# Windowed softmax attention and SiLU MLP, then linear attention, on images

A Trainium2 kernel in raw Bass, and a series of changes to it. Each change is traced through the code, then its result is given.

The kernel takes eight images of 128 channels by 32 by 32 tokens and handles each as two halves of 512 tokens. Every engine runs its own stream: a prologue, the first image unrolled, a `Fori(1, IMAGES - 1)` loop, the last image and an epilogue. SP loads inputs and spreads q and v into block layouts, Pool makes constants, reciprocal deviations and low parts, PE does transposes and matmuls into eight PSUM banks, ACT does exp, SiLU and high parts, and DVE does statistics, maxima and the remaining low parts. All cross-engine order comes from semaphores, whose wait values are constants or come from `n`, `of_parity`, `image` and `halves`, which compute them from the loop index.

## The inputs

The reference program's inputs, by name, type and shape:

~~~text
x: float32 [8, 128, 32, 32]
L0_conv_ln1_g: float32 [128]
L0_conv_ln1_b: float32 [128]
L0_conv_in_w: float32 [384, 128]
L0_conv_in_b: float32 [384]
L0_conv_out_w: float32 [128, 128]
L0_conv_out_b: float32 [128]
L0_conv_ln2_g: float32 [128]
L0_conv_ln2_b: float32 [128]
L0_conv_fc1_w: float32 [256, 128]
L0_conv_fc1_b: float32 [256]
L0_conv_fc2_w: float32 [128, 256]
L0_conv_fc2_b: float32 [128]
L1_conv_wq: float32 [64, 128]
L1_conv_bq: float32 [64]
L1_conv_wk: float32 [64, 128]
L1_conv_bk: float32 [64]
L1_conv_wv: float32 [64, 128]
L1_conv_bv: float32 [64]
L1_conv_wo: float32 [128, 64]
L1_conv_bo: float32 [128]
~~~

## The kernel

This version passes the check below. Parts that the changes do not touch are left out, as marked.

~~~python
from contextlib import ExitStack
import concourse.bass as bass
from concourse import mybir
F32 = mybir.dt.float32
F32R = mybir.dt.float32r
BF16 = mybir.dt.bfloat16
ACT = mybir.ActivationFunctionType
ALU = mybir.AluOpType
AXIS_X = mybir.AxisListType.X
IMAGES, C, SIDE = 8, 128, 32
WIN = 8
KEYS = WIN * WIN
TOKENS = SIDE * SIDE
HALF = TOKENS // 2
WH = HALF // KEYS
PAIRS = WH // 2
HEADS, DH = 8, 16
QUADS = 4
HIDDEN = 256
E = 64
EPS = 1e-5
SCORE_SCALE = DH ** -0.5
VB = DH + 1
Q_, K_, O_, F1_, F2_ = 0, 1, 2, 3, 5
class Loop:
    def __init__(self, eng, i):
        self.eng, self.i, self.kept = eng, i, {}
    def number(self, a, b):
        if isinstance(self.i, int):
            return a * self.i + b
        if (a, b) not in self.kept:
            self.kept[a, b] = self.eng.snap(self.i * a + b)
        return self.kept[a, b]
    def half(self, c):
        return Half(self, c)
    def halves(self, c):
        both = self.number(2, 2 * c + 2)
        return both + 1 if isinstance(self.i, int) and self.i + c == IMAGES - 1 else both
    def image(self, c, times=1):
        return self.number(times, times * (c + 1))
    def follows(self, c):
        return not isinstance(self.i, int) or self.i + c >= 0
class Half:
    tiles, cols, early = range(4), slice(0, HALF), False
    def __init__(self, loop, c):
        self.loop, self.c, self.par = loop, c, c % 2
    def n(self, back=0, times=1, less=0):
        return self.loop.number(2 * times, times * (self.c - back + 1) - less)
    def of_parity(self, back=0, times=1):
        return self.loop.number(times, times * ((self.c - back) // 2 + 1))
    def follows(self, back):
        return not isinstance(self.loop.i, int) or 2 * self.loop.i + self.c - back >= 0
    def first_image(self):
        return not self.follows(2)
    def second(self):
        return self.follows(1) and not self.follows(2)
class Part(Half):
    def __init__(self, loop, part):
        super().__init__(loop, 1)
        self.part, self.early = part, part == 0
        self.tiles, self.cols = range(2 * part, 2 * part + 2), slice(part * HALF // 2, (part + 1) * HALF // 2)
    def n(self, back=0, times=1, less=0):
        return times * (2 * IMAGES - back + (0 if back else self.part))
def build(nc, x, ln1_g, ln1_b, in_w, in_b, out_w, out_b, ln2_g, ln2_b, fc1_w, fc1_b, fc2_w, fc2_b,
          wq, bq, wk, bk, wv, bv, wo, bo, out):
    ctx = ExitStack()
    with ctx:
        def sb(name, shape, dt=F32):
            return ctx.enter_context(nc.sbuf_tensor(name, shape, dt))
        def sem(name):
            return ctx.enter_context(nc.semaphore(name))
        def sems(name, n):
            return [sem(f"{name}{k}") for k in range(n)]
# ... lines 74 to 144 left out
        def bank(name):
            return ctx.enter_context(nc.psum_tensor(name, [128, 512], F32))
        p_score = bank("p_score")
        p_scoreT = bank("p_scoreT")
        p_attn = bank("p_attn")
        p_a = [bank("p_a0"), bank("p_a1")]
        p_c = [bank("p_c0"), bank("p_c1")]
        p_d = bank("p_d")
        qkv_w_dma, w_dma, w_late_dma = sem("qkv_w_dma"), sem("w_dma"), sem("w_late_dma")
        ident_set, const_ready = sem("ident_set"), sem("const_ready")
        q_zero_set, v_const_set = sems("q_zero_set", 2), sem("v_const_set")
        wT_ready, wT_kept, bias_ready, bias_kept = sem("wT_ready"), sem("wT_kept"), sem("bias_ready"), sem("bias_kept")
        ob_kept, w_scaled, w_high, w_ready = sem("ob_kept"), sem("w_scaled"), sem("w_high"), sem("w_ready")
        x_dma, x_first_dma = sems("x_dma", 2), sems("x_first_dma", 2)
        x_res_set = sem("x_res_set")
        xT_ready, ln1_stats, ln1_mv, ln1_var, ln1_rstd, xn_tok_set = (
            sem("xT_ready"), sem("ln1_stats"), sem("ln1_mv"), sem("ln1_var"), sem("ln1_rstd"), sem("xn_tok_set"))
        xnT_ready, xn_high, xn_low, xn_full = sem("xnT_ready"), sem("xn_high"), sem("xn_low"), sem("xn_full")
        q_ready, q_high, q_low, k_ready, k_high, k_low = (
# ... lines 164 to 183 left out
        exp_table, silu_table = sem("exp_table"), sem("silu_table")
        pool_waits, pe_waits, dve_waits = sem("pool_waits"), sem("pe_waits"), sem("dve_waits")
        Q_HIGH_ELSEWHERE, Q_LOW_ELSEWHERE = 2, 1
        QKV_W_LOADS, W_LOADS, W_LATE_LOADS = 4, 12, 5
        def col(k, n=1, rows=128):
            return cols[0:rows, k:k + n]
        def in_windows(half, v):
            return half.rearrange("p (v win row c) -> p v win row c", v=2, win=4, row=WIN)[:, v]
        def in_rows(half, v):
            return half.rearrange("p (v row win c) -> p v win row c", v=2, row=WIN, win=4)[:, v]
        def c_banks(h):
            return p_a if h.early else p_c
        def x_of(h):
            return (x_first if h.first_image() else x_in)[:, h.par, :]
        def x_landed(h):
            return (x_first_dma[h.par], 16) if h.first_image() else (x_dma[h.par], h.of_parity(2, times=16))
        def norm_banks(h):
            return p_c if h.second() else p_a
        def images(eng, prologue, step_even, step_odd, epilogue):
            prologue(Loop(eng, 0))
            first, last = Loop(eng, 0), Loop(eng, IMAGES - 1)
            step_even(first, more=True, c=False)
            step_odd(first, more=True, d=False)
            with eng.Fori(1, IMAGES - 1) as i:
                body = Loop(eng, i)
                step_even(body, more=True, c=True)
                step_odd(body, more=True, d=True)
            step_even(last, more=False, c=True)
            step_odd(last, more=False, d=True)
            epilogue(last)
        block = ctx.enter_context(nc.Block())
        @block.sync
        def _(sp):
            def load(dst, src, done=w_dma):
                sp.dma_start(dst, src).then_inc(done, 16)
            def column(v, n=1):
                return v.rearrange("(n p) -> p n", n=n)
            x_rows = x.rearrange("b c (h row) win -> b h c (row win)", h=2)
            def load_x(h):
                src = x_rows[h.loop.number(1, h.c // 2), h.par]
                if h.follows(4):
                    sp.wait_ge(xT_ready, h.n(2))
                if h.follows(4):
                    sp.wait_ge(x_res_set, h.n(2))
                sp.dma_start(x_of(h), src).then_inc(x_landed(h)[0], 16)
            first = Loop(sp, 0)
            load_x(first.half(0))
            load(in_w_rows[:], in_w.rearrange("(n p) c -> p n c", n=3), qkv_w_dma)
            with nc.allow_non_contiguous_dma(reason="biases and gains, one element per partition"):
                load(col(B1), column(ln1_b), qkv_w_dma)
                load(col(G1), column(ln1_g), qkv_w_dma)
                load(col(INB, 3), column(in_b, 3), qkv_w_dma)
            load_x(first.half(1))
            load(out_w_rows[:], out_w)
# ... lines 238 to 247 left out
            def load_late():
# ... lines 249 to 253 left out
                load(kv_bias[:, E:2 * E], bass.AP(bv.tensor, 0, [[0, 128], [1, E]]), w_late_dma)
            def spread_first_q(h):
                sp.wait_ge(q_high, h.n())
                for j in range(2):
                    head_pair = slice(32 * j, 32 * j + 32)
                    sp.dma_start(qd_h[head_pair, h.par, j, :].bitcast(F32), q_h[head_pair, :].bitcast(F32)
                                 ).then_inc(q_high_dma, 16)
                sp.wait_ge(q_low, h.n())
                for j in range(3):
                    head_pair = slice(32 * j, 32 * j + 32)
                    sp.dma_start(qd_l[head_pair, h.par, j, :].bitcast(F32), q_l[head_pair, :].bitcast(F32)
                                 ).then_inc(q_low_dma, 16)
            def spread_q(h):
                sp.wait_ge(q_high, h.n())
                if h.follows(2):
                    sp.wait_ge(scoreT_ready[PAIRS - 1], h.n(2))
                for j in range(QUADS):
                    head_pair = slice(32 * j, 32 * j + 32)
                    sp.dma_start(qd_h[head_pair, h.par, j, :].bitcast(F32), q_h[head_pair, :].bitcast(F32)
                                 ).then_inc(q_high_dma, 16)
                sp.wait_ge(q_low, h.n())
                for j in range(QUADS):
                    head_pair = slice(32 * j, 32 * j + 32)
                    sp.dma_start(qd_l[head_pair, h.par, j, :].bitcast(F32), q_l[head_pair, :].bitcast(F32)
                                 ).then_inc(q_low_dma, 16)
            def spread_v(h):
                sp.wait_ge(v_kept, h.n())
                if h.follows(2):
                    sp.wait_ge(attn_ready[PAIRS - 1], h.n(2))
                slot = vd[:, h.par].rearrange("row (p win) a d j -> row p win a (d j)", win=2)
                for a in range(2):
# ... lines 285 to 287 left out
            def store(loop, c):
                for half in range(2):
                    dst = out.rearrange("b c (h row) win -> b h c (row win)", h=2)[loop.number(1, c), half]
                    sp.wait_ge(fin_kept[half], loop.image(c))
                    sp.dma_start(dst, out_sb[:, half, :]).then_inc(out_dma[half], 16)
            def prologue(loop):
                load_x(loop.half(2))
                sp.wait_ge(q_zero_set[0], 2)
                spread_first_q(loop.half(0))
                sp.wait_ge(v_const_set, 5)
                spread_v(loop.half(0))
                load_late()
                sp.wait_ge(q_zero_set[1], 2)
            def step_even(loop, more, c):
                if more and c:
# ... lines 303 to 312 left out
            def epilogue(loop):
                store(loop, 0)
                for half in range(2):
                    sp.wait_ge(out_dma[half], 16 * IMAGES)
            images(sp, prologue, step_even, step_odd, epilogue)
        @block.gpsimd
        def _(pool):
            pool.memset(ident[:], 0.0).then_inc(ident_set, 1)
            pool.wait_ge(ident_set, 1)
            pool.affine_select(out=ident[:], in_=ident[:], compare_op=ALU.not_equal, fill=1.0, base=0,
                               pattern=[[-1, 128]], channel_multiplier=1).then_inc(ident_set, 1)
            pool.wait_ge(ident_set, 2)
            pool.tensor_scalar(neg_ident[:], ident[:], -1.0, None, ALU.mult).then_inc(const_ready, 1)
            pool.memset(minus_half[:], -0.5).then_inc(const_ready, 1)
            pool.memset(vd[:], 0.0).then_inc(v_const_set, 1)
            pool.wait_ge(v_const_set, 1)
            def set_sum_columns(s):
                for a in range(2):
                    pool.memset(vd[64 * a:64 * a + 64, s, :, a, DH, :], 1.0).then_inc(v_const_set, 1)
            def waited():
                pool.sem_inc(pool_waits, 1)
            def residual(h):
                pool.wait_ge(*x_landed(h))
                if h.follows(2):
                    pool.wait_ge(y1_ready, h.n(2))
                waited()
                for v in range(2):
                    last = pool.tensor_scalar(in_windows(x_res[:, h.par, :], v), in_rows(x_of(h), v),
                                              out_b2[:, 0:1], None, ALU.add)
                last.then_inc(x_res_set, 1)
            def rstd(h, mv, mv_set, var_set, out_, out_set, read):
                pool.wait_ge(mv_set, h.n())
# ... lines 345 to 347 left out
                tiles = slice(h.tiles[0], h.tiles[-1] + 1)
                pool.tensor_scalar(out_[:, tiles], mv[:, tiles, 1], EPS, None, ALU.add).then_inc(var_set, 1)
                pool.wait_ge(var_set, h.n())
                pool.tensor_tensor(out_[:, tiles], out_[:, tiles], minus_half[:, tiles], ALU.pow).then_inc(out_set, 1)
            def k_low_block(h):
# ... lines 353 to 356 left out
                pool.tensor_scalar(kd_l[:, h.par, :, 0, :], k_l[:].bitcast(F32).rearrange("p (win k) -> p win k", k=KEYS),
                                   head_a[:, 0:1], None, ALU.mult).then_inc(kd_low[0], 1)
            def hidden_low(h, t):
                pool.wait_ge(hid_high[t], h.n())
# ... lines 361 to 365 left out
            def y2_low_part(h):
                pool.wait_ge(y2_high, h.n())
                pool.tensor_tensor(y2_l[:, h.par, h.cols], y2[:, h.cols], y2_h[:, h.par, h.cols].bitcast(F32), ALU.subtract
                                   ).then_inc(y2_low, 1)
            def rstd1_of(h):
                rstd(h, mv1, ln1_mv, ln1_var, rstd1, ln1_rstd, xn_tok_set)
            def rstd2_of(h):
                rstd(h, mv2, ln2_mv, ln2_var, rstd2, ln2_rstd, yn_tok_set)
            def qkv_weights_low():
                pool.wait_ge(w_high, 1)
                pool.tensor_tensor(wl[:, 0:2], w_full[:, 0:2], wh[:, 0:2].bitcast(F32), ALU.subtract).then_inc(w_ready, 1)
            def weights_low():
                pool.wait_ge(w_high, 2)
                pool.tensor_tensor(wl[:, 2:7], w_full[:, 2:7], wh[:, 2:7].bitcast(F32), ALU.subtract).then_inc(w_ready, 1)
            def spread_first_q(h):
                pool.wait_ge(q_zero_set[0], 2)
                pool.wait_ge(q_high, h.n())
                for j in range(2, QUADS):
                    head_pair = slice(32 * j, 32 * j + 32)
                    pool.dma_start(qd_h[head_pair, h.par, j, :].bitcast(F32), q_h[head_pair, :].bitcast(F32)
                                   ).then_inc(first_q_high_dma[j - 2], 16)
                pool.wait_ge(q_low, h.n())
                head_pair = slice(32 * (QUADS - 1), 32 * QUADS)
                pool.dma_start(qd_l[head_pair, h.par, QUADS - 1, :].bitcast(F32), q_l[head_pair, :].bitcast(F32)
                               ).then_inc(first_q_low_dma, 16)
            def prologue(loop):
                rstd1_of(loop.half(0))
                qkv_weights_low()
                pool.wait_ge(w_ready, 1)
                set_sum_columns(0)
                set_sum_columns(1)
                pool.wait_ge(v_const_set, 5)
                rstd1_of(loop.half(1))
                spread_first_q(loop.half(0))
                pool.memset(qd_h[:, 1].bitcast(F32), 0.0).then_inc(q_zero_set[1], 1)
                pool.memset(qd_l[:, 1].bitcast(F32), 0.0).then_inc(q_zero_set[1], 1)
            def step(loop, b, with_a, with_next, with_c, with_tail, with_last=False):
                a, next_a, c, tail = loop.half(b.c + 1), loop.half(b.c + 2), loop.half(b.c - 1), loop.half(b.c - 2)
                if with_tail:
                    y2_low_part(tail)
                if with_c:
                    rstd2_of(c)
                if with_c and not with_tail:
                    residual(b)
                if with_a and with_c:
                    residual(a)
                if with_a:
                    k_low_block(a)
                if with_next:
                    rstd1_of(next_a)
                if not with_c:
                    weights_low()
                    pool.wait_ge(ob_kept, 1)
                    residual(b)
                if with_c:
                    hidden_low(c, 0)
                if with_last:
                    rstd2_of(Part(loop, 0))
                if with_c:
                    hidden_low(c, 1)
            def step_even(loop, more, c):
                step(loop, loop.half(0), True, more, c, c)
            def step_odd(loop, more, d):
                step(loop, loop.half(1), more, more, True, d, not more)
# ... lines 430 to 437 left out
        def _(pe):
            def three_passes(dst, blocks, moving):
                passes = [(weight, moving_part) for (b_h, b_l), (m_h, m_l) in zip(blocks, moving)
                          for weight, moving_part in ((b_h, m_h), (b_h, m_l), (b_l, m_h))]
                for k, (weight, moving_part) in enumerate(passes):
                    last = pe.matmul(dst, weight, moving_part, start=k == 0, stop=k == len(passes) - 1)
                return last
            def weights(b):
                return wh[:, b, :], wl[:, b, :]
            def load_qkv_weights(other):
                pe.wait_ge(qkv_w_dma, 16 * QKV_W_LOADS)
                for k in range(3):
                    last = pe.transpose(p_score[:, C * k:C * k + C], in_w_rows[:, k, :], ident[:])
                last.then_inc(wT_ready, 1)
                a_transpose(other)
                pe.wait_ge(wT_kept, 1)
                for k in range(3):
                    last = pe.matmul(p_d[:, k:k + 1], wT[:, k, :], col(B1), start=True, stop=True)
                last.then_inc(bias_ready, 1)
            def load_weights():
                pe.wait_ge(w_dma, 16 * W_LOADS)
                pe.wait_ge(xn_tok_set, 2)
                pe.wait_ge(xn_full, 2)
                blocks = [out_w_rows[:]] + [fc1_rows[:, k, :] for k in range(2)] + \
                         [fc2_rows[:, 0:C], fc2_rows[:, C:2 * C]] + [kv_rows[:]]
                for k, weight in enumerate(blocks):
                    pe.transpose(p_c[k // 4][:, C * (k % 4):C * (k % 4) + C], weight, ident[:])
                pe.transpose(p_c[1][:, 2 * C:3 * C], wo_rows[:], ident[:]).then_inc(wT_ready, 1)
            def load_biases():
                pe.wait_ge(wT_kept, 2)
                pe.wait_ge(bias_kept, 1)
                for k in range(2):
                    pe.matmul(p_d[:, 3 + k:4 + k], wT[:, 4 + k, :], col(B2), start=True, stop=True)
                pe.matmul(p_d[:, 8:9], wT[:, 3, :], qkv_b[:, 2:3], start=True, stop=True).then_inc(bias_ready, 1)
            def a_transpose(h):
                pe.wait_ge(*x_landed(h))
                if h.follows(2):
                    pe.wait_ge(v_kept, h.n(1))
                for t in range(4):
                    last = pe.transpose(norm_banks(h)[0][:, C * t:C * t + C], x_of(h)[:, C * t:C * t + C], ident[:])
                last.then_inc(xT_ready, 1)
            def a_back(h):
                pe.wait_ge(xn_tok_set, h.n())
                if h.follows(2):
                    pe.wait_ge(k_high, h.n(1))
                if h.follows(2):
                    pe.wait_ge(k_low, h.n(1))
                for t in range(4):
                    last = pe.transpose(norm_banks(h)[1][:, C * t:C * t + C], xn_tok[:, t, :], ident[:])
                last.then_inc(xnT_ready, 1)
            def a_q(h):
                pe.wait_ge(xn_high, h.n())
                pe.wait_ge(xn_low, h.n())
                if h.second():
                    pe.wait_ge(v_kept, h.n(1))
                three_passes(p_a[0][:], [weights(Q_)], [(xn_h[:], xn_l[:])]).then_inc(q_ready, 1)
            def a_k(h):
                pe.wait_ge(xn_full, h.n())
                if h.second():
                    pe.wait_ge(k_high, h.n(1))
                    pe.wait_ge(k_low, h.n(1))
                three_passes(p_a[1][:], [weights(K_)], [(xn_h[:], xn_l[:])]).then_inc(k_ready, 1)
            def a_v(h):
                pe.wait_ge(q_high, h.n())
                pe.wait_ge(q_low, h.n())
                for p in range(PAIRS):
                    last = pe.matmul(p_a[0][:, C * p:C * p + C], xn[:, C * p:C * p + C], wv_cols[:],
                                     start=True, stop=True)
                last.then_inc(v_ready, 1)
            def b_score(h, p):
                if p == 0:
                    pe.wait_ge(q_high_dma, h.n(times=16 * QUADS, less=16 * Q_HIGH_ELSEWHERE))
                    if not h.follows(1):
                        pe.wait_ge(first_q_high_dma[0], 16)
                        pe.wait_ge(first_q_high_dma[1], 16)
                    pe.wait_ge(kd_high[0], h.n())
                    pe.wait_ge(kd_high[1], h.n())
                    if h.follows(1):
                        pe.wait_ge(max_ready[PAIRS - 1], h.n(1))
                else:
                    pe.wait_ge(max_ready[p - 1], h.n())
                for j in range(QUADS):
                    for win, rows in ((1, 2 * KEYS), (0, KEYS)):
                        last = pe.matmul(p_score[0:rows, 2 * KEYS * j:2 * KEYS * (j + 1)],
                                         qd_h[:, h.par, j, 2 * KEYS * p:2 * KEYS * p + rows],
                                         kd_h[:, h.par, 2 * p + win], start=True, stop=True)
                last.then_inc(score_ready[p], 1)
            def b_scoreT(h, p):
                if p == 0:
                    pe.wait_ge(q_low_dma, h.n(times=16 * QUADS, less=16 * Q_LOW_ELSEWHERE))
                    if not h.follows(1):
                        pe.wait_ge(first_q_low_dma, 16)
                    pe.wait_ge(kd_low[0], h.n())
                    pe.wait_ge(kd_low[1], h.n())
                    if h.follows(1):
                        pe.wait_ge(probs_ready[PAIRS - 1], h.n(1))
                else:
                    pe.wait_ge(probs_ready[p - 1], h.n())
                dst = p_scoreT[:].rearrange("row (win j q) -> row win j q", win=2, j=QUADS)
                for win in range(2):
                    window = 2 * p + win
# ... lines 539 to 546 left out
            def b_attn(h, p):
                pe.wait_ge(probs_ready[p], h.n())
                if p == 0:
                    pe.wait_ge(v_dma, h.n(times=16 * 4))
                    if h.follows(1):
                        pe.wait_ge(o_tok_ready[PAIRS - 1], h.n(1))
# ... lines 553 to 572 left out
            def c_project(h):
                pe.wait_ge(o_high, h.n())
                pe.wait_ge(o_low, h.n())
                pe.wait_ge(w_ready, 2)
                three_passes(c_banks(h)[0][:, h.cols], [weights(O_)], [(o_h[:, h.cols], o_l[:, h.cols])]
                             ).then_inc(proj_ready, 1)
# ... lines 579 to 609 left out
            def d_kvT(loop, c, tiles=range(8)):
                pe.wait_ge(kv_kept, loop.halves(c) - 1 if tiles[-1] < 7 else loop.halves(c))
                if loop.follows(c - 1):
                    pe.wait_ge(fin_kept[1], loop.image(c - 1))
# ... lines 614 to 619 left out
            def d_bT(loop, c):
                pe.wait_ge(kvT_kept, loop.image(c))
                pe.sem_inc(pe_waits, 1)
                pe.matmul(p_d[0:E, 0:C], kvT[:], wT[:, 9, :], start=True, stop=True).then_inc(bT_ready, 1)
            def d_mT(loop, c):
                pe.wait_ge(bT_kept, loop.image(c))
                if not loop.follows(c - 1):
                    pe.wait_ge(w_late_dma, 16 * W_LATE_LOADS)
                pe.matmul(p_d[:, 0:C], wq_rows[:], bT[:], start=True, stop=True)
                pe.matmul(p_d[:, C:C + 1], bT[:], col(BQ, rows=E), start=True, stop=True).then_inc(mT_ready, 1)
            def d_final(loop, c, half, dst):
                if half == 0:
                    pe.wait_ge(m_high, loop.image(c))
                    pe.wait_ge(m_low, loop.image(c))
                    pe.wait_ge(d_kept, loop.image(c))
                    pe.wait_ge(y2_low, loop.halves(c))
                elif dst is p_d:
                    pe.wait_ge(fin_kept[0], loop.image(c))
                three_passes(dst[:], [(m_h[:], m_l[:])], [(y2_h[:, half], y2_l[:, half])]
                             ).then_inc(fin_ready[half], 1)
            def prologue(loop):
                a = loop.half(0)
                pe.wait_ge(ident_set, 2)
                a_transpose(a)
                load_qkv_weights(loop.half(1))
                a_back(a)
                pe.wait_ge(w_ready, 1)
                a_q(a)
                a_k(a)
                a_back(loop.half(1))
                a_v(a)
                pe.wait_ge(const_ready, 4)
            def step(loop, b, with_a, with_next, with_c, with_tail, with_d, with_last=False):
                a, next_a, c, tail = loop.half(b.c + 1), loop.half(b.c + 2), loop.half(b.c - 1), loop.half(b.c - 2)
                b_score(b, 0)
                if not with_c:
                    a_q(a)
                if with_a and with_c:
                    a_back(a)
                if with_c:
                    c_transpose(c)
                b_score(b, 1)
                b_scoreT(b, 0)
                if not with_c:
                    a_k(a)
                if with_c:
                    c_project(c)
                b_score(b, 2)
                if with_tail:
                    c_fc2(tail)
                b_attn(b, 0)
                if with_c:
                    c_yT(c)
                if with_tail:
                    c_kv(tail)
                if with_a and with_c:
                    a_q(a)
                    a_k(a)
                b_scoreT(b, 1)
                b_score(b, 3)
                if with_d:
                    d_kvT(loop, -1)
                b_attn(b, 1)
                if with_a:
                    a_v(a)
                if with_d:
                    d_bT(loop, -1)
                b_scoreT(b, 2)
                if with_d:
                    d_mT(loop, -1)
                if not with_c:
                    load_weights()
                if with_next:
                    a_transpose(next_a)
                if with_c:
                    c_back(c)
                if with_last:
                    c_transpose(Part(loop, 0))
                b_attn(b, 2)
                if with_d:
                    d_final(loop, -1, 0, p_d)
                b_scoreT(b, 3)
                if with_last:
                    c_project(Part(loop, 0))
                if with_c:
                    c_fc1(c, 0)
                    c_fc1(c, 1)
                if with_d:
                    d_final(loop, -1, 1, p_d)
                if not with_c:
                    load_biases()
                b_attn(b, 3)
# ... lines 712 to 742 left out
        def _(act):
            def load_exp_table(h):
                if h.follows(1):
                    act.wait_ge(exp_table, h.n(1))
                act.activation(table_sink[:, 0:1], ident[:, 0:1], ACT.Exp).then_inc(exp_table, 1)
            def load_silu_table(h):
                if h.follows(1):
                    act.wait_ge(silu_table, h.n(1))
                act.activation(table_sink[:, 1:2], ident[:, 0:1], ACT.Silu).then_inc(silu_table, 1)
            def load_qkv_weights():
                act.wait_ge(wT_ready, 1)
                act.activation(wT[:, 0:3, :], p_score[:, 0:3 * C], ACT.Copy).then_inc(wT_kept, 1)
                act.wait_ge(wT_kept, 1)
                act.activation(w_full[:, Q_:K_ + 1, :], wT[:, 0:2, :], ACT.Copy, scale=col(G1)).then_inc(w_scaled, 1)
                act.activation(wv_cols[:].rearrange("p (a d j) -> p a d j", a=2, d=DH),
                               wT[:, 2, :].rearrange("p (j a d) -> p a d j", j=QUADS, a=2), ACT.Copy, scale=col(G1))
                act.wait_ge(w_scaled, 1)
                act.activation(wh[:, 0:2], w_full[:, 0:2], ACT.Copy).then_inc(w_high, 1)
# ... lines 761 to 770 left out
            def first_xn(h):
                act.wait_ge(xnT_ready, h.n())
                if h.follows(1):
                    act.wait_ge(q_ready, h.n(1))
                if h.follows(1):
                    act.wait_ge(v_ready, h.n(1))
                for v in range(2):
                    last = act.activation(in_windows(xn_h[:], v), in_rows(norm_banks(h)[1][:], v), ACT.Copy)
                last.then_inc(xn_high, 1)
                act.wait_ge(xn_low, h.n())
                for v in range(2):
                    last = act.activation(in_windows(xn[:], v), in_rows(norm_banks(h)[1][:], v), ACT.Copy)
                last.then_inc(xn_full, 1)
# ... lines 784 to 787 left out
                if h.follows(1):
                    act.wait_ge(v_ready, h.n(1))
                for dst, done in ((xn_h, xn_high), (xn, xn_full)):
                    for v in range(2):
                        last = act.activation(in_windows(dst[:], v), in_rows(p_a[1][:], v), ACT.Copy)
                    last.then_inc(done, 1)
            def a_q(h):
                act.wait_ge(q_ready, h.n())
                if h.follows(1):
                    act.wait_ge(q_high_dma, h.n(1, times=16 * QUADS, less=16 * Q_HIGH_ELSEWHERE))
                if h.second():
                    act.wait_ge(first_q_high_dma[0], 16)
                    act.wait_ge(first_q_high_dma[1], 16)
                act.activation(q_h[:], p_a[0][:], ACT.Identity, bias=qkv_b[:, 0:1]).then_inc(q_high, 1)
            def a_k(h):
                act.wait_ge(k_ready, h.n())
                if h.follows(1):
                    act.wait_ge(kd_high[0], h.n(1))
                if h.follows(1):
                    act.wait_ge(kd_high[1], h.n(1))
                act.activation(k_h[:], p_a[1][:], ACT.Identity, bias=qkv_b[:, 1:2]).then_inc(k_high, 1)
            def a_k_block(h, a):
# ... lines 810 to 812 left out
                act.activation(kd_h[:, h.par, :, a, :], k_h[:].bitcast(F32).rearrange("p (win k) -> p win k", k=KEYS),
                               ACT.Copy, scale=head_a[:, a:a + 1]).then_inc(kd_high[a], 1)
            def a_v(h):
                act.wait_ge(v_ready, h.n())
                if h.follows(1):
                    act.wait_ge(v_dma, h.n(1, times=16 * 4))
                act.activation(v_tok[:], p_a[0][:], ACT.Copy).then_inc(v_kept, 1)
            def b_exp(h, p):
# ... lines 821 to 833 left out
            def c_y2(h):
                act.wait_ge(y2_ready, h.n())
                if h.follows(2):
                    act.wait_ge(fin_ready[h.par], h.of_parity(2))
                act.activation(y2_h[:, h.par, h.cols], y2[:, h.cols], ACT.Copy).then_inc(y2_high, 1)
            def c_o(h):
                act.wait_ge(oT_ready, h.n())
# ... lines 841 to 858 left out
            def d_out(loop, c, half):
                act.wait_ge(fin_ready[half], loop.image(c))
                if loop.follows(c - 1):
                    act.wait_ge(out_dma[half], loop.image(c - 1, times=16))
                for v in range(2):
                    last = act.activation(in_rows(out_sb[:, half, :], v), in_windows(p_d[:], v), ACT.Identity,
                                          bias=d_col[:, 0:1])
                last.then_inc(fin_kept[half], 1)
            def prologue(loop):
                a = loop.half(0)
                act.wait_ge(ident_set, 2)
                act.activation(table_sink[:, 2:3], ident[:, 0:1], ACT.Exp)
                act.activation(qd_l[:, 0], ident[:, 0:1].unsqueeze(2).to_broadcast([128, QUADS, HALF]), ACT.Copy, scale=0.0
                               ).then_inc(q_zero_set[0], 1)
                load_qkv_weights()
                first_xn(a)
                act.wait_ge(const_ready, 4)
                act.wait_ge(bias_kept, 1)
                a_q(a)
                a_k(a)
                a_k_block(a, 0)
                a_k_block(a, 1)
                a_v(a)
                first_xn(loop.half(1))
            def step(loop, b, with_a, with_next, with_c, with_tail, with_d, with_last=False):
                a, next_a, c, tail = loop.half(b.c + 1), loop.half(b.c + 2), loop.half(b.c - 1), loop.half(b.c - 2)
                load_exp_table(b)
                if with_a and with_c:
                    a_xn(a)
                if not with_c:
                    a_q(a)
                b_exp(b, 0)
                if not with_c:
                    a_k(a)
                    a_k_block(a, 0)
                b_widen(b, 2)
                if with_tail:
                    c_y2(tail)
                if with_a and with_c:
                    a_q(a)
                    a_k(a)
                b_exp(b, 1)
                if with_a and with_c:
                    a_k_block(a, 0)
                if with_a:
                    a_v(a)
                b_exp(b, 2)
                if not with_c:
                    load_weights()
                if with_c:
                    c_yn(c)
                if with_last:
                    c_o(Part(loop, 0))
                if with_a:
                    a_k_block(a, 1)
                if with_d:
                    d_out(loop, -1, 0)
                b_exp(b, 3)
                load_silu_table(b)
                if with_c:
                    c_silu(c, 0)
                    c_silu(c, 1)
                if not with_last:
                    c_o(b)
                if with_d and not with_last:
                    d_out(loop, -1, 1)
# ... lines 925 to 944 left out
        def _(dve):
# ... lines 946 to 954 left out
            def head_columns():
                dve.wait_ge(ident_set, 2)
                heads = ident[:].rearrange("p (j a d) -> p a j d", j=QUADS, a=2)
                for a in range(2):
                    dve.tensor_reduce(head_a[:, a:a + 1], heads[:, a], mybir.AxisListType.XY, ALU.add
                                      ).then_inc(const_ready, 1)
            def statistics(h, src, ready, stats, stats_set):
                dve.wait_ge(ready, h.n())
                for t in h.tiles:
                    last = dve.bn_stats(stats[:, t, :], src[:, C * t:C * t + C])
                last.then_inc(stats_set, 1)
            def aggregate(h, stats, stats_set, mv, mv_set, read):
# ... lines 967 to 972 left out
                last.then_inc(mv_set, 1)
            def normalise(h, dst, src, mv, rstd, rstd_set, done, read):
                dve.wait_ge(rstd_set, h.n())
                if h.follows(1):
# ... lines 977 to 987 left out
            def a_xn(h):
                dve.wait_ge(xn_high if h.first_image() else xn_full, h.n())
                if h.follows(1):
                    dve.wait_ge(k_ready, h.n(1))
                for v in range(2):
                    last = dve.tensor_tensor(in_windows(xn_l[:], v), in_rows(norm_banks(h)[1][:], v),
                                             in_windows(xn_h[:].bitcast(F32), v), ALU.subtract)
                last.then_inc(xn_low, 1)
            def a_q(h):
                dve.wait_ge(q_high, h.n())
                if h.follows(1):
                    dve.wait_ge(q_low_dma, h.n(1, times=16 * QUADS, less=16 * Q_LOW_ELSEWHERE))
                if h.second():
                    dve.wait_ge(first_q_low_dma, 16)
                dve.scalar_tensor_tensor(q_l[:], p_a[0][:], qkv_b[:, 0:1], q_h[:].bitcast(F32),
                                         ALU.add, ALU.subtract).then_inc(q_low, 1)
            def a_k(h):
                dve.wait_ge(k_high, h.n())
                if h.follows(1):
                    dve.wait_ge(kd_low[0], h.n(1))
                if h.follows(1):
                    dve.wait_ge(kd_low[1], h.n(1))
                dve.scalar_tensor_tensor(k_l[:], p_a[1][:], qkv_b[:, 1:2], k_h[:].bitcast(F32),
                                         ALU.add, ALU.subtract).then_inc(k_low, 1)
            def a_k_low_block(h, a=1):
# ... lines 1013 to 1015 left out
                dve.tensor_scalar(kd_l[:, h.par, :, a, :], k_l[:].bitcast(F32).rearrange("p (win k) -> p win k", k=KEYS),
                                  head_a[:, a:a + 1], None, ALU.mult).then_inc(kd_low[a], 1)
            def b_max(h, p):
                dve.wait_ge(score_ready[p], h.n())
# ... lines 1020 to 1075 left out
            def c_kv(h):
                dve.wait_ge(kv_ready, h.n())
                if h.follows(2):
                    dve.wait_ge(kvT_ready, h.of_parity(2))
                tiles = slice(h.tiles[0], h.tiles[-1] + 1)
                dve.tensor_tensor(kv_tok[:, h.par, tiles], c_banks(h)[1][:].rearrange("row (t e) -> row t e", t=4)[:, tiles],
# ... lines 1082 to 1114 left out
            def prologue(loop):
                a, other = loop.half(0), loop.half(1)
                head_columns()
                a_stats(a)
                a_aggregate(a)
                a_norm(a)
                a_stats(other)
                a_aggregate(other)
                load_qkv_biases()
                a_xn(a)
                a_norm(other)
                a_q(a)
                a_k(a)
                a_k_low_block(a, 0)
                a_k_low_block(a, 1)
                a_xn(other)
            def step(loop, b, with_a, with_next, with_c, with_tail, with_d, with_last=False):
                a, next_a, c, tail = loop.half(b.c + 1), loop.half(b.c + 2), loop.half(b.c - 1), loop.half(b.c - 2)
                b_max(b, 0)
                b_widen(b, 0)
                if not with_c:
                    a_q(a)
                if with_c:
                    c_o(c)
                b_max(b, 1)
                b_widen(b, 1)
                if with_c:
                    c_y1(c)
                b_max(b, 2)
                if with_a and with_c:
                    a_xn(a)
                if with_tail:
                    c_y2(tail)
                b_norm(b, 0)
                if with_c:
                    c_stats(c)
                if with_tail:
                    c_kv(tail)
                if with_a and with_c:
                    a_q(a)
                b_max(b, 3)
                if with_d:
                    d_kvT(loop, -1)
                if with_c:
                    c_norm(c)
                if with_a:
                    a_k(a)
                if with_d:
                    d_bT(loop, -1)
                b_norm(b, 1)
                b_widen(b, 3)
                if with_d:
                    d_mT(loop, -1)
                if with_next:
                    a_stats(next_a)
                if with_c:
                    c_yn(c)
                if with_next:
                    a_aggregate(next_a)
                if with_last:
                    c_o(Part(loop, 0))
                b_norm(b, 2)
                if with_a:
                    a_k_low_block(a)
                if with_last:
                    c_y1(Part(loop, 0))
                if with_next:
                    a_norm(next_a)
                if not with_c:
                    load_biases()
                b_norm(b, 3)
# ... lines 1186 to 1214 left out
_INS = ['x', 'L0_conv_ln1_g', 'L0_conv_ln1_b', 'L0_conv_in_w', 'L0_conv_in_b', 'L0_conv_out_w', 'L0_conv_out_b',
        'L0_conv_ln2_g', 'L0_conv_ln2_b', 'L0_conv_fc1_w', 'L0_conv_fc1_b', 'L0_conv_fc2_w', 'L0_conv_fc2_b',
        'L1_conv_wq', 'L1_conv_bq', 'L1_conv_wk', 'L1_conv_bk', 'L1_conv_wv', 'L1_conv_bv', 'L1_conv_wo', 'L1_conv_bo']
def kernel(**inputs):
# ... lines 1219 to 1223 left out
    for name in _INS:
        a = np.ascontiguousarray(inputs[name])
        arrays[f"in_{name}"] = a
        args.append(nc.dram_tensor(f"in_{name}", a.shape, mybir.dt.from_np(a.dtype), kind="ExternalInput").ap())
    args.append(nc.dram_tensor("out", (IMAGES, C, SIDE, SIDE), F32, kind="ExternalOutput").ap())
# ... lines 1229 to 1232 left out
~~~

## The check

Each version is built for the chip and then run in the instruction-level simulator with its race detector on. The run must end, and the outputs must be finite and agree with the reference within bounds. A version can fail by a data race (a PSUM bank conflict among them), a semaphore race, a deadlock, NaN or inf, wrong values, a read of memory that it has not written, or a refusal by the build. The simulator fills memory that was never written with NaN and refuses most reads of bytes that still belong to an earlier tile.

## Change 1, to the kernel above

~~~diff
--- before.py
+++ after.py
@@ -648,7 +648,7 @@
                 a_k(a)
                 a_back(loop.half(1))
                 a_v(a)
-                pe.wait_ge(const_ready, 4)
+                pe.wait_ge(const_ready, 3)
             def step(loop, b, with_a, with_next, with_c, with_tail, with_d, with_last=False):
                 a, next_a, c, tail = loop.half(b.c + 1), loop.half(b.c + 2), loop.half(b.c - 1), loop.half(b.c - 2)
                 b_score(b, 0)
~~~

The change lowers the PE prologue's last wait on `const_ready` from 4 to 3, while `neg_ident`, `minus_half` and the two `head_a` columns still make four increments. Two things are to be checked: whether `neg_ident` is complete before PE first reads it, whichever three increments arrive first, and whether every other constant PE depends on after the prologue is ordered by another semaphore.

`const_ready` receives four increments of 1: Pool's `tensor_scalar` into `neg_ident`, Pool's `memset` of `minus_half`, and the two `tensor_reduce` instructions of DVE's `head_columns`. ACT's prologue keeps `act.wait_ge(const_ready, 4)`, and its `a_q(a)`, which makes the first increment of `q_high`, stands behind that wait. On PE, `a_v(a)` is the call directly before the lowered wait, and it opens with `pe.wait_ge(q_high, h.n())`, where `h.n()` for half 0 is 2·0 + 1 = 1. PE passes that line only after `const_ready` has stood at 4, so a wait for 3 is already met and no choice among arrivals is left. `neg_ident` is complete before `step` begins.

The other constants have their own order. `ident` is covered by `pe.wait_ge(ident_set, 2)` at the head of the prologue. `minus_half` is read by Pool in `rstd`, and `head_a` reaches PE inside the key blocks, which `b_score` awaits through `kd_high[0]` and `kd_high[1]` and `b_scoreT` through `kd_low[0]` and `kd_low[1]`. The ones in `vd` lie behind `sp.wait_ge(v_const_set, 5)` and `v_dma`.

Verdict: it passes the check.

Result: the version passed the check.

## Change 2, to the kernel above

~~~diff
--- before.py
+++ after.py
@@ -872,7 +872,7 @@
                                ).then_inc(q_zero_set[0], 1)
                 load_qkv_weights()
                 first_xn(a)
-                act.wait_ge(const_ready, 4)
+                act.wait_ge(const_ready, 3)
                 act.wait_ge(bias_kept, 1)
                 a_q(a)
                 a_k(a)
~~~

The change lowers the ACT prologue's wait on `const_ready`, which stands before `bias_kept`, from 4 to 3. Two things are to be checked: whether the wait on `bias_kept` orders both `head_columns` reductions on DVE before ACT goes on, and whether both columns of `head_a` are written before `a_k_block` reads them as its scale, whichever three increments of `const_ready` arrive first.

DVE's prologue calls `head_columns()` first, `load_qkv_biases()` seventh and `a_xn(a)` eighth. ACT's `first_xn(a)` stands before the lowered wait and contains `act.wait_ge(xn_low, h.n())`, which is 1 for half 0 and is met by the last `tensor_tensor` of DVE's `a_xn(a)`. DVE works its queue in strict order, and the increment of `xn_low` sits on a DVE instruction that comes later than both reductions. Both reductions are therefore finished before ACT reaches `const_ready` or `bias_kept`; the order does not rest on `bias_kept` alone.

For `a_k_block`, which reads `head_a[:, a:a + 1]` as its scale, three of four increments could by number alone leave out one column. Here DVE's two are already in the count, so only a Pool increment can be the third. That one comes from `neg_ident`, which is not the scale that ACT reads. Both columns are written, and PE's separate `pe.wait_ge(const_ready, 4)` is unchanged.

Verdict: it passes the check.

Result: the version passed the check.

## Change 3, to the kernel above

This one passes the check and is taken as given; later changes start from it.

~~~diff
--- before.py
+++ after.py
@@ -444,6 +444,10 @@
                 return last
             def weights(b):
                 return wh[:, b, :], wl[:, b, :]
+            def keep_clock(n):
+                pe.wait_ge(const_ready, 1)
+                for _ in range(n):
+                    pe.matmul(p_attn[:, 0:C], neg_ident[:], neg_ident[:], start=True, stop=True)
             def load_qkv_weights(other):
                 pe.wait_ge(qkv_w_dma, 16 * QKV_W_LOADS)
                 for k in range(3):
~~~

## Change 4, on top of change 3

~~~diff
--- before.py
+++ after.py
@@ -453,6 +453,7 @@
                 for k in range(3):
                     last = pe.transpose(p_score[:, C * k:C * k + C], in_w_rows[:, k, :], ident[:])
                 last.then_inc(wT_ready, 1)
+                keep_clock(8)
                 a_transpose(other)
                 pe.wait_ge(wT_kept, 1)
                 for k in range(3):
@@ -644,9 +645,12 @@
             def prologue(loop):
                 a = loop.half(0)
                 pe.wait_ge(ident_set, 2)
+                keep_clock(12)
                 a_transpose(a)
                 load_qkv_weights(loop.half(1))
+                keep_clock(8)
                 a_back(a)
+                keep_clock(24)
                 pe.wait_ge(w_ready, 1)
                 a_q(a)
                 a_k(a)
~~~

The change calls `keep_clock` four times in the PE prologue and in `load_qkv_weights`, so that extra matmuls of `neg_ident` go into `p_attn`. Two things are to be checked: whether `p_attn` holds nothing live during these calls and is started afresh by `b_attn`, and whether `const_ready` at 1 implies that Pool's write of `neg_ident` is complete, given the increments from `minus_half` and `head_columns`.

The four calls put 12, 8, 8 and 24 matmuls into `p_attn[:, 0:C]`, each with `start=True, stop=True`. All run in PE's prologue, one of them through `load_qkv_weights`, and PE's first `b_attn` comes later on the same queue behind `pe.wait_ge(probs_ready[p], h.n())`. Matmuls complete in program order, so the bank is free of these writes by then, and this place is not what decides.

`const_ready` has four increments from two engines. Pool adds one for `neg_ident` and one for `minus_half`; DVE's `head_columns` adds two. Pool's `tensor_scalar` and DVE's reductions both start from `ident_set` at 2, and no line orders one before the other. `keep_clock(12)` comes right after PE's own `pe.wait_ge(ident_set, 2)`, with no other wait of PE before it.

Let `ident_set` reach 2 and DVE finish its first `tensor_reduce`. `const_ready` goes from 0 to 1, `pe.wait_ge(const_ready, 1)` passes, and PE reads `neg_ident[:]` while Pool may still be writing it. A value of 1 does not say which engine counted, so the wait races.

Verdict: it fails with a semaphore race.

Result: the version failed with a semaphore race.

~~~text
SemaphoreRace: PE (I-463) waits for semaphore $104 const_ready >= 1, which can be met by DVE (I-2386) (incremented it to 1) and also by Pool (I-238) (incremented it to 3), Pool (I-239) (incremented it to 4): on hardware the wait may pass after either.
~~~
